# Filler matmuls on the tensor engine during the kernel's start-up phase

A Trainium2 kernel in raw Bass, reviewed for correctness before it was run.

## The reference

~~~python
import numpy as np
import jax
import jax.numpy as jnp
def _softmax(x, axis=-1):
    return jax.nn.softmax(x, axis=axis)
def _gelu(x):
    return jax.nn.gelu(x, approximate=True)
def _silu(x):
    return jax.nn.silu(x)
def _sigmoid(x):
    return jax.nn.sigmoid(x)
def _layernorm(x, axis=-1, eps=1e-05):
    m = jnp.mean(x, axis=axis, keepdims=True)
    v = jnp.var(x, axis=axis, keepdims=True)
    return (x - m) / jnp.sqrt(v + eps)
def _scatter_add(tgt, idx, src, axis=0):
    return tgt.at[idx].add(src)
def _segment_sum(src, seg, n):
    return jax.ops.segment_sum(src, seg, n)
kernel_name = 'mk_prb_d1_jaxref_r8_426401'
def setup_inputs(seed: int=0):
    np.random.seed(seed)
    _w = jnp.asarray
    def _L0_attn_setup():
        import jax, jax.numpy as jnp
        import numpy as np
        B, S, D, L = (4, 256, 128, 4)
        def _retention(x, wkqv):
            d = x.shape[-1]
            k, q, v = jnp.split(x @ wkqv, 3, axis=-1)
            qkt = jnp.einsum('bid,bjd->bij', q, k) / jnp.sqrt(jnp.float32(d))
            s = x.shape[1]
            row_norm = 1.0 + jnp.sqrt(jnp.arange(s, dtype=x.dtype))[None, :, None]
            r = jnp.tril(qkt) / row_norm
            denom = jnp.clip(jnp.abs(r.sum(-1, keepdims=True)), 1.0, None)
            r = r / denom
            return jnp.einsum('bij,bjd->bid', r, v)
        def _groupnorm1(y, g, b, eps=1e-05):
            mu = y.mean(axis=(1, 2), keepdims=True)
            var = y.var(axis=(1, 2), keepdims=True)
            return (y - mu) / jnp.sqrt(var + eps) * g + b
        def _layernorm(y, g, b, eps=1e-05):
            mu = y.mean(-1, keepdims=True)
            var = y.var(-1, keepdims=True)
            return (y - mu) / jnp.sqrt(var + eps) * g + b
        key = jax.random.key(seed)
        ks = jax.random.split(key, 6)
        w = lambda k, shape: jax.random.normal(k, shape, jnp.float32) * 0.02
        return {'x': jax.random.normal(ks[0], (B, S, D), jnp.float32), 'Wkqv': w(ks[1], (L, D, 3 * D)), 'Wm1': w(ks[2], (L, D, 2 * D)), 'bm1': jnp.zeros((L, 2 * D), jnp.float32), 'Wm2': w(ks[3], (L, D, D)), 'bm2': jnp.zeros((L, D), jnp.float32), 'gn_g': jnp.ones((L, D), jnp.float32), 'gn_b': jnp.zeros((L, D), jnp.float32), 'Wf1': w(ks[4], (L, D, 2 * D)), 'bf1': jnp.zeros((L, 2 * D), jnp.float32), 'Wf2': w(ks[5], (L, 2 * D, D)), 'bf2': jnp.zeros((L, D), jnp.float32), 'ln_g': jnp.ones((L, D), jnp.float32), 'ln_b': jnp.zeros((L, D), jnp.float32)}
    _L0_attn_in = _L0_attn_setup()
    def _L0_ffn_setup():
        import jax, jax.numpy as jnp
        import numpy as np
        B, S, D_IN, D_OUT, E, K = (2, 256, 128, 128, 8, 2)
        key = jax.random.key(seed)
        k1, k2, k3, k4 = jax.random.split(key, 4)
        scale = 1.0 / np.sqrt(D_IN)
        return {'inputs': jax.random.normal(k1, (B, S, D_IN), dtype=jnp.float32), 'Wg': jax.random.normal(k2, (E, D_IN), dtype=jnp.float32) * scale, 'We': jax.random.normal(k3, (E, D_OUT, D_IN), dtype=jnp.float32) * scale, 'be': jax.random.normal(k4, (E, D_OUT), dtype=jnp.float32) * scale}
    _L0_ffn_in = _L0_ffn_setup()
    _d = {'L0_attn_x': _L0_attn_in['x'], 'L0_attn_Wkqv': _L0_attn_in['Wkqv'], 'L0_attn_Wm1': _L0_attn_in['Wm1'], 'L0_attn_bm1': _L0_attn_in['bm1'], 'L0_attn_Wm2': _L0_attn_in['Wm2'], 'L0_attn_bm2': _L0_attn_in['bm2'], 'L0_attn_gn_g': _L0_attn_in['gn_g'], 'L0_attn_gn_b': _L0_attn_in['gn_b'], 'L0_attn_Wf1': _L0_attn_in['Wf1'], 'L0_attn_bf1': _L0_attn_in['bf1'], 'L0_attn_Wf2': _L0_attn_in['Wf2'], 'L0_attn_bf2': _L0_attn_in['bf2'], 'L0_attn_ln_g': _L0_attn_in['ln_g'], 'L0_attn_ln_b': _L0_attn_in['ln_b'], 'L0_ffn_Wg': _L0_ffn_in['Wg'], 'L0_ffn_We': _L0_ffn_in['We'], 'L0_ffn_be': _L0_ffn_in['be']}
    _x0 = _d['L0_attn_x']
    _d['L0_attn_x'] = jax.random.normal(jax.random.fold_in(jax.random.key(seed), 1), (8, 512, 128), dtype=_x0.dtype)
    del _x0
    return _d
def reference(L0_attn_x, L0_attn_Wkqv, L0_attn_Wm1, L0_attn_bm1, L0_attn_Wm2, L0_attn_bm2, L0_attn_gn_g, L0_attn_gn_b, L0_attn_Wf1, L0_attn_bf1, L0_attn_Wf2, L0_attn_bf2, L0_attn_ln_g, L0_attn_ln_b, L0_ffn_Wg, L0_ffn_We, L0_ffn_be):
    def _L0_attn_ref(x, Wkqv, Wm1, bm1, Wm2, bm2, gn_g, gn_b, Wf1, bf1, Wf2, bf2, ln_g, ln_b):
        import jax, jax.numpy as jnp
        import numpy as np
        B, S, D, L = (4, 256, 128, 4)
        def _retention(x, wkqv):
            d = x.shape[-1]
            k, q, v = jnp.split(x @ wkqv, 3, axis=-1)
            qkt = jnp.einsum('bid,bjd->bij', q, k) / jnp.sqrt(jnp.float32(d))
            s = x.shape[1]
            row_norm = 1.0 + jnp.sqrt(jnp.arange(s, dtype=x.dtype))[None, :, None]
            r = jnp.tril(qkt) / row_norm
            denom = jnp.clip(jnp.abs(r.sum(-1, keepdims=True)), 1.0, None)
            r = r / denom
            return jnp.einsum('bij,bjd->bid', r, v)
        def _groupnorm1(y, g, b, eps=1e-05):
            mu = y.mean(axis=(1, 2), keepdims=True)
            var = y.var(axis=(1, 2), keepdims=True)
            return (y - mu) / jnp.sqrt(var + eps) * g + b
        def _layernorm(y, g, b, eps=1e-05):
            mu = y.mean(-1, keepdims=True)
            var = y.var(-1, keepdims=True)
            return (y - mu) / jnp.sqrt(var + eps) * g + b
        def block(h, p):
            wk, w1, b1, w2, b2, gg, gb, wf1, bf1_, wf2, bf2_, lg, lb = p
            r = _retention(h, wk)
            m = r @ w1 + b1
            a, gate = jnp.split(m, 2, axis=-1)
            m = a * jax.nn.silu(gate) @ w2 + b2
            m = _groupnorm1(m, gg, gb)
            y = m + h
            f = jax.nn.gelu(y @ wf1 + bf1_, approximate=False) @ wf2 + bf2_
            return (_layernorm(f + y, lg, lb), None)
        params = (Wkqv, Wm1, bm1, Wm2, bm2, gn_g, gn_b, Wf1, bf1, Wf2, bf2, ln_g, ln_b)
        out, _ = jax.lax.scan(block, x, params)
        return out
    def _L0_ffn_ref(inputs, Wg, We, be):
        import jax, jax.numpy as jnp
        import numpy as np
        B, S, D_IN, D_OUT, E, K = (2, 256, 128, 128, 8, 2)
        logits = jnp.einsum('bsd,ed->bse', inputs, Wg)
        topw, sel = jax.lax.top_k(logits, K)
        topw = jax.nn.softmax(topw.astype(jnp.float32), axis=-1).astype(inputs.dtype)
        cw = jnp.sum(jax.nn.one_hot(sel, E, dtype=topw.dtype) * topw[..., None], axis=-2)
        y = jnp.einsum('bsd,eod->bseo', inputs, We) + be
        return jnp.einsum('bseo,bse->bso', y, cw)
    x = L0_attn_x
    xn = _layernorm(x, axis=-1)
    x = x + _L0_attn_ref(xn, L0_attn_Wkqv, L0_attn_Wm1, L0_attn_bm1, L0_attn_Wm2, L0_attn_bm2, L0_attn_gn_g, L0_attn_gn_b, L0_attn_Wf1, L0_attn_bf1, L0_attn_Wf2, L0_attn_bf2, L0_attn_ln_g, L0_attn_ln_b) + _L0_ffn_ref(xn, L0_ffn_Wg, L0_ffn_We, L0_ffn_be)
    return x
_drawn_inputs = setup_inputs
def setup_inputs(seed=0):
    import zlib
    import numpy as np
    out = dict(_drawn_inputs(seed))
    spreads = {'L0_attn_bm1': (0.0, 0.8),
     'L0_attn_bm2': (0.0, 0.8),
     'L0_attn_gn_g': (1.0, 0.2),
     'L0_attn_gn_b': (0.0, 0.1),
     'L0_attn_bf1': (0.0, 0.8),
     'L0_attn_bf2': (0.0, 0.1),
     'L0_attn_ln_g': (1.0, 0.2),
     'L0_attn_ln_b': (0.0, 0.1)}
    factors = {'L0_attn_Wkqv': 8.0, 'L0_attn_Wm1': 8.0, 'L0_attn_Wm2': 8.0}
    for name, (base, spread) in spreads.items():
        noise = np.random.default_rng([zlib.crc32(name.encode()), seed]).standard_normal(out[name].shape)
        drawn = base * np.exp(spread * noise) if base else spread * noise
        out[name] = jnp.asarray(drawn.astype(out[name].dtype))
    for name, factor in factors.items():
        out[name] = (out[name] * factor).astype(out[name].dtype)
    return out
~~~

## The kernel before

This version passed the check below.

Parts that the change does not touch are left out, as marked.

~~~python
from contextlib import ExitStack
import concourse.bass as bass
from concourse import mybir
F32 = mybir.dt.float32
F32R = mybir.dt.float32r
ALU = mybir.AluOpType
ACT = mybir.ActivationFunctionType
AX = mybir.AxisListType
P = 128
EPS = 1e-5
AUG = P + 2
HALF_B1A, HALF_B1G, B1G, B2, GN_G, GN_B, BF1A, BF1B, BF2, LN_G, LN_B = range(11)
def retention_moe(nc, x, Wkqv, Wm1, bm1, Wm2, bm2, gn_g, gn_b, Wf1, bf1, Wf2, bf2, ln_g, ln_b,
                  Wg, We, be, constants, out):
    NB, S, D = x.shape
    L = Wkqv.shape[0]
    E = Wg.shape[0]
    C = S // P
    ITEMS = NB * L
    LAST = ITEMS - NB
    CHUNKS = NB * C
    CE = C * E
    HALF = E // 2
    BATCH = NB // 2
    RC = BATCH * C
    assert D == P and C == 4 and ITEMS == CHUNKS and RC * E == P
    ctx = ExitStack()
    with ctx:
        def sb(name, *shape, dtype=F32):
            return ctx.enter_context(nc.sbuf_tensor(name, list(shape), dtype))
        def sem(name):
            return ctx.enter_context(nc.semaphore(name))
# ... lines 33 to 37 left out
        preference = const[:, 2 * P + C:]
        mean_of = sb("mean_of", P, P)
        minus_half = sb("minus_half", P, C)
        kqv = sb("kqv", P, L, 3 * D)
# ... lines 42 to 100 left out
        pair = ctx.enter_context(nc.psum_tensor("pair", [P, 2, 512], F32))
        banks = [pair[:, 0, :], pair[:, 1, :]] + [ctx.enter_context(nc.psum_tensor(f"bank{j}", [P, 512], F32)) for j in range(2, 8)]
        G_BANK = banks[4]
        GRAM_BANK = banks[2]
        SCORE_BANK = banks[4]
        OT_BANK = banks[3]
        MIX_A_BANK = banks[2]
        MIX_G_BANK = banks[1]
        MIXED_BANK = banks[6]
        GN_BANK = banks[4]
        FEED_B_BANK = banks[4]
        FEED_A_BANK = banks[0]
        BACK_BANK = banks[5]
        Z_BANK = banks[7]
        V_BANK = banks[3]
        EXPERT_A_BANK = banks[5]
        EXPERT_B_BANK = banks[2]
# ... lines 118 to 120 left out
        x_loaded = [sem(f"x_loaded{k}") for k in range(NB)]
        ones_set, means_set, zeros_set, stored = several("ones_set means_set zeros_set stored")
        shift_done, kqv_shifted, kqv_turned, kqv_t_set, folded, a_set, b_rounded, b_set = several(
            "shift_done kqv_shifted kqv_turned kqv_t_set folded a_set b_rounded b_set")
# ... lines 125 to 171 left out
            sp.dma_start(wf2[:, :, :, :], Wf2.rearrange("l (h p) n -> p l h n", h=2)).then_inc(wf2_in, 16)
            for k in range(5, NB):
                load_x(k)
            sp.dma_start(kqv[:, 1:], Wkqv[1:].rearrange("l p n -> p l n")).then_inc(kqv_in, 16)
            sp.dma_start(wm1[:, 1:], Wm1[1:].rearrange("l p n -> p l n")).then_inc(wm1_in, 16)
            sp.dma_start(expert_rows[:, :, :], We.rearrange("e o d -> o e d")).then_inc(experts_in, 16)
            sp.dma_start(ln_bc[:, 0], ln_g[L - 1].partition_broadcast(P)).then_inc(bc_in, 16)
            sp.dma_start(ln_bc[:, 1], ln_b[L - 1].partition_broadcast(P)).then_inc(bc_in, 16)
            sp.wait_ge(zeros_set, 1)
            for j in range(P // E):
                sp.dma_start(expert_b[E * j:E * j + E, j % C], be).then_inc(be_in, 16)
            for k in range(NB):
                sp.wait_ge(result_set, k + 1)
                sp.dma_start(out[k].rearrange(by_chunk, p=P), x_in[:, k]).then_inc(stored, 16)
            sp.wait_ge(stored, 16 * NB)
        @block.tensor
        def _(pe):
            def vacated(n, *tenants, at=()):
                for item, reader, count in at:
                    if item == n:
                        if reader is not None:
                            pe.wait_ge(reader, count)
                        return
                for reader, back in tenants:
                    if 0 <= n - back < ITEMS:
                        pe.wait_ge(reader, n - back + 1)
                        return
            def product(dst, weights, moving, rest=None):
                pe.matmul(dst, weights(0), moving(0), start=True, stop=False)
                pe.matmul(dst, weights(1), moving(0), start=False, stop=False)
                if rest:
                    pe.wait_ge(*rest)
                return pe.matmul(dst, weights(0), moving(1), start=False, stop=True)
            def turn(dst, chunks):
                for c in range(C):
                    mm = pe.transpose(dst[:, c * P:(c + 1) * P], chunks(c), ident)
                return mm
            def turn_in(k, bank):
                pe.wait_ge(xn_set, k + 1)
                turn(bank, lambda c: va[:, k, c, 0:D]).then_inc(xn_turned, 1)
            def ask_gate(j, bank, sequences):
                pe.wait_ge(xt_set, sequences[-1] + 1)
                for k in sequences:
                    for c in range(C):
                        i = k * C + c
                        mm = pe.matmul(bank[:, i * E:(i + 1) * E], vt[:, k, c * P:(c + 1) * P], gate_w[:, :],
                                       start=True, stop=True)
                mm.then_inc(logits_done, 1)
            def turn_experts(h, bank):
                pe.wait_ge(experts_in, 16)
                turn(bank, lambda e: expert_rows[:, h * HALF + e, :]).then_inc(expert_t, 1)
            def turn_route(bank):
                pe.wait_ge(route_set, 1)
                for b in range(2):
                    mm = pe.transpose(bank[:, b * P:(b + 1) * P],
                                      route[:, b * RC:(b + 1) * RC, :].rearrange("p c e -> p (c e)"), ident)
                mm.then_inc(route_turned, 1)
            def shift_weights(l, bank):
                pe.wait_ge(kqv_in, 16)
                pe.wait_ge(derived, 1)
                pe.matmul(bank[:, 0:3 * D], shift_w[:, l - 1, :], kqv[:, l, :], start=True, stop=True).then_inc(shift_done, 1)
            def turn_kqv(l, bank):
                if l:
                    pe.wait_ge(kqv_shifted, l)
                for j in range(3):
                    mm = pe.transpose(bank[:, j * D:(j + 1) * D], kqv[:, l, j * D:(j + 1) * D], ident)
                mm.then_inc(kqv_turned, 1)
            def fold(l, bank):
                pe.wait_ge(kqv_t_set, l + 1)
                pe.wait_ge(*((wm1_in, 16) if l else (wm10_in, 16)))
                pe.matmul(bank[:, 0:D], kqv_t[:, D:2 * D], kqv_t[:, 0:D], start=True, stop=True)
                pe.matmul(bank[:, D:3 * D], kqv_t[:, 2 * D:], wm1[:, l, :], start=True, stop=True).then_inc(folded, 1)
            def project(n):
                l, k = divmod(n, NB)
                pe.wait_ge(*((v_taken, n - NB + 1) if l else (xt_set, k + 1)))
                if k == 0:
                    pe.wait_ge(a_set, l + 1)
                vacated(n, (gelu_b, 5), (gn_veps, 4), (scores_set, 1), at=((3, xt_set, 6),))
                pe.matmul(G_BANK[:, :], a_w[:, l, :], vt[:, k, :], start=True, stop=True).then_inc(g_done, 1)
            def gram(n):
                l, k = divmod(n, NB)
                pe.wait_ge(*((v_set, n - NB + 1) if l else (xn_set, k + 1)))
                vacated(n, (prod_b, 7), (a_in_set, 4), (past_set, 1), at=((6, logits_set, 4),))
                for c in range(C - 1):
                    mm = pe.matmul(GRAM_BANK[:, c * AUG:c * AUG + D + 1], va[:, k, c, 0:D], va[:, k, c, 0:D + 1],
                                   start=True, stop=True)
                mm.then_inc(gram_done, 1)
            def score(n):
                k = n % NB
                pe.wait_ge(gt_set, n + 1)
                vacated(n, (gt_set, 0))
                for c in range(C):
                    of = slice(c * P, (c + 1) * P)
                    mm = pe.matmul(SCORE_BANK[:, of], vt[:, k, of], gt[:, n % 2, of], start=True, stop=True)
                mm.then_inc(scores_done, 1)
            def attend(n, c):
                dst = o_sums[:, c // 2, c % 2, 0:D + 1]
                of = slice(c * P, (c + 1) * P)
                mm = pe.matmul(dst, scores[:, n % 2, of], va[:, n % NB, c, 0:D + 1], start=True, stop=(c == 0))
                if c:
                    mm = pe.matmul(dst, gt[:, n % 2, of], past[:, n % 3, c - 1, 0:D + 1], start=False, stop=True)
                return mm
            def attend_first(n):
                pe.wait_ge(scores_set, n + 1)
                vacated(n, (gelu_a, 4), (o_set, 1))
                vacated(n, (gated_set, 2), (o_set, 1), at=((0, xt_set, 3), (4, kqv_t_set, 3),))
                attend(n, 0)
            def attend_second(n):
                pe.wait_ge(past_one, n + 1)
                attend(n, 1)
            def attend_rest(n):
                pe.wait_ge(past_set, n + 1)
                attend(n, 2)
                attend(n, 3).then_inc(o_done, 1)
            def turn_o(n):
                pe.wait_ge(o_half, n + 1)
                vacated(n, (v_taken, 6), (ot_rest, 1), at=((0, kqv_shifted, 1), (1, kqv_t_set, 2), (6, route_t_set, 1), (22, b_set, 4), (30, ot_rest, 30), (31, v_taken, 25),))
                for c in range(C):
                    if c == C // 2:
                        pe.wait_ge(o_set, n + 1)
                    mm = pe.transpose(OT_BANK[:, c * P:(c + 1) * P], o_tok[:, n % 2, c, :], ident)
                mm.then_inc(ot_done, 1)
            def mix(n, bank, cols, done):
                l = n // NB
                pe.wait_ge(ot_set, n + 1)
                if n % NB == 0:
                    pe.wait_ge(b_set, l + 1)
                product(bank[:, :], lambda part: b_w[:, l, part, cols], lambda part: ot[:, n % 2, part, :],
                        (ot_rest, n + 1)).then_inc(done, 1)
            def mix_a(n):
                vacated(n, (past_set, -3), (prod_b, 4))
                mix(n, MIX_A_BANK, slice(0, D), mix_a_done)
            def mix_gate(n):
                vacated(n, (o_set, -1), (gated_set, 1))
                mix(n, MIX_G_BANK, slice(D, 2 * D), mix_g_done)
            def mix_out(n):
                if n == 0:
                    pe.wait_ge(wm2_in, 16)
                pe.wait_ge(mixed_set, n + 1)
                vacated(n, (gn_done, 1), at=((0, expert_set, 2),))
                pe.matmul(MIXED_BANK[:, :], wm2[:, n // NB, :], mixed[:, :], start=True, stop=True).then_inc(mixed_done, 1)
            def group_mean(n):
                if n == 0:
                    pe.wait_ge(means_set, 1)
                pe.wait_ge(gn_means, n + 1)
                vacated(n, (scores_set, -3), (gelu_b, 2))
                pe.matmul(GN_BANK[:, 0:1], mean_of[:, :], gn_m[:, n % 2:n % 2 + 1], start=True, stop=True).then_inc(gn_mean, 1)
            def group_var(n):
                pe.wait_ge(gn_parts, n + 1)
                pe.matmul(GN_BANK[:, 2:3], mean_of[:, :], gn_p[:, n % 2:n % 2 + 1], start=True, stop=True).then_inc(gn_var, 1)
            def feed_b(n):
                if n == 0:
                    pe.wait_ge(wf1_in, 16)
                pe.wait_ge(y_set, n + 1)
                vacated(n, (gn_veps, -1), (gelu_b, 1))
                pe.matmul(FEED_B_BANK[:, :], wf1[:, n // NB, D:], y[:, n % 2, :], start=True, stop=True).then_inc(f1b_done, 1)
            def feed_a(n):
                if n == 0:
                    pe.wait_ge(wf1_in, 16)
                pe.wait_ge(y_set, n + 1)
                vacated(n, (o_set, -3), (gelu_a, 1))
                pe.matmul(FEED_A_BANK[:, :], wf1[:, n // NB, 0:D], y[:, n % 2, :], start=True, stop=True).then_inc(f1a_done, 1)
            def back_b(n):
                if n == 0:
                    pe.wait_ge(wf2_in, 16)
                pe.wait_ge(gelu_b, n + 1)
                vacated(n, (prod_a, 1), at=((0, kqv_t_set, 4),))
                pe.matmul(BACK_BANK[:, :], wf2[:, n // NB, 1, :], gelu[:, n % 2, 1, :], start=True, stop=False)
            def back_a(n):
                pe.wait_ge(gelu_a, n + 1)
                pe.matmul(BACK_BANK[:, :], wf2[:, n // NB, 0, :], gelu[:, n % 2, 0, :], start=False, stop=True).then_inc(f2_done, 1)
            def turn_z(n):
                pe.wait_ge(z_set, n + 1)
                vacated(n, (v_set, 1), at=((0, b_set, 3),))
                turn(Z_BANK, lambda c: zt[:, c * P:(c + 1) * P]).then_inc(z_turned, 1)
            def turn_v(n):
                pe.wait_ge(v_set, n + 1)
                vacated(n, (ot_rest, -5), (v_taken, 1), at=((24, ot_rest, 31), (25, ot_rest, 32), (26, v_taken, 26),))
                turn(V_BANK, lambda c: va[:, n % NB, c, 0:D]).then_inc(v_turned, 1)
            def route_bias(n):
                if n == LAST:
                    pe.wait_ge(route_t_set, 1)
                    pe.wait_ge(be_in, 16 * (P // E))
                b, j = divmod(n - LAST, BATCH)
                of = slice(j * CE, (j + 1) * CE)
                vacated(n, (ot_rest, -5), (v_taken, 1), at=((24, ot_rest, 31), (25, ot_rest, 32), (26, v_taken, 26),))
                pe.matmul(V_BANK[:, :], route_t[of, b, :], expert_b[of, :, :].rearrange("p c d -> p (c d)"),
                          start=True, stop=True).then_inc(bias_done, 1)
            def ask_experts(n, h, bank, done):
                pe.wait_ge(xn_rest, n // C + 1)
                if n == 0:
                    pe.wait_ge(expert_set, h + 1)
                cols = slice(h * HALF * D, (h + 1) * HALF * D)
                product(bank[:, :], lambda part: xn[:, part, n, :], lambda part: expert_w[:, part, cols]).then_inc(done, 1)
            def ask_experts_a(n):
                vacated(n, (z_set, 0))
                ask_experts(n, 0, EXPERT_A_BANK, experts_a)
            def ask_experts_b(n):
                vacated(n, (a_in_set, -3), (prod_b, 1))
                ask_experts(n, 1, EXPERT_B_BANK, experts_b)
            pe.wait_ge(consts_in, 16)
            pe.wait_ge(kqv0_in, 16)
            turn_kqv(0, banks[0])
            fold(0, banks[1])
            pe.wait_ge(gate_in, 16)
            pe.transpose(banks[2][:, 0:E], gate_rows[:, :], ident[0:E, 0:E]).then_inc(gate_t, 1)
            turn_in(0, banks[3])
            pe.wait_ge(rows_in, 16 * 10)
            pe.transpose(banks[4][:, 0:10 * L], rows[:, :], ident[0:10 * L, 0:10 * L]).then_inc(params_t, 1)
            pe.wait_ge(kqv_t_set, 1)
            pe.wait_ge(b_set, 1)
            pe.wait_ge(params_set, 1)
            pe.wait_ge(gate_set, 1)
            pe.wait_ge(xt_set, 1)
            def slot(n):
                step(gram, n)
                step(ask_experts_a, n - 7)
                step(attend_first, n - 2)
                step(turn_v, n - 8, 0, LAST)
                if n == 6:
                    pe.wait_ge(logits_set, 3)
                    fold(2, banks[7])
                if n == 2:
                    turn_in(3, banks[6])
                if n == 3:
                    pe.wait_ge(logits_set, 1)
                    shift_weights(2, banks[7])
                if n == 6:
                    pe.wait_ge(xt_set, 7)
                    turn_kqv(3, banks[5])
                step(turn_z, n - 7)
                step(attend_second, n - 2)
                step(project, n - 1)
                if n == 8:
                    pe.wait_ge(v_taken, 1)
                    turn_route(banks[3])
                step(route_bias, n - 9, LAST)
                step(attend_rest, n - 2)
                if n == 2:
                    turn_in(4, banks[5])
                    pe.wait_ge(xt_set, 2)
                    shift_weights(1, banks[3])
                if n == 1:
                    turn_in(2, banks[1])
                if n == 3:
                    pe.wait_ge(logits_set, 2)
                    turn_experts(0, banks[5])
                    pe.wait_ge(ot_rest, 1)
                    turn_kqv(1, banks[3])
                if n == 5:
                    pe.wait_ge(b_set, 2)
                    ask_gate(2, banks[7], (5, 6))
                if n == 24:
                    pe.wait_ge(v_taken, 17)
                    fold(3, banks[3])
                step(mix_out, n - 4)
                if n == 4:
                    pe.wait_ge(expert_set, 1)
                    shift_weights(3, banks[5])
                step(score, n - 1)
                step(mix_a, n - 3)
                if n == 3:
                    pe.wait_ge(xt_set, 4)
                    turn_experts(1, banks[6])
                step(back_b, n - 6)
                step(mix_gate, n - 3)
                step(group_mean, n - 4)
                if n == 2:
                    pe.wait_ge(xt_set, 5)
                    ask_gate(1, banks[5], (3, 4))
                step(turn_o, n - 2)
                if n == 3:
                    pe.wait_ge(kqv_shifted, 2)
                    fold(1, banks[7])
                if n == 1:
                    ask_gate(0, banks[7], (0, 1, 2))
                if n == 0:
                    turn_in(1, banks[3])
                if n == 5:
                    pe.wait_ge(a_in_set, 3)
                    turn_in(7, banks[2])
                step(back_a, n - 6)
                if n == 4:
                    pe.wait_ge(kqv_shifted, 3)
                    turn_in(6, banks[5])
                step(ask_experts_b, n - 6)
                step(group_var, n - 4)
                if n == 5:
                    pe.wait_ge(xt_set, 8)
                    ask_gate(3, banks[2], (7,))
                step(feed_a, n - 5)
                if n == 3:
                    pe.wait_ge(scores_set, 3)
                    turn_in(5, banks[4])
                if n == 5:
                    pe.wait_ge(gated_set, 3)
                    turn_kqv(2, banks[1])
                step(feed_b, n - 5)
            for n in range(ITEMS + 9):
                slot(n)
        @block.scalar
        def _(act):
            first = 0
            for source, halves in ((bm1, 2), (bm2, 1), (gn_g, 1), (gn_b, 1), (bf1, 2), (bf2, 1), (ln_g, 1), (ln_b, 1)):
                for h in range(halves):
                    act.dma_start(rows[first:first + L, :], source[:, h * D:(h + 1) * D]).then_inc(rows_in, 16)
                    first += L
            def set_xt(k, bank):
                act.wait_ge(xn_turned, k + 1)
                act.copy(vt[:, k, :], bank[:, :]).then_inc(xt_set, 1)
            def set_logits(j, bank, sequences):
                act.wait_ge(logits_done, j + 1)
                of = slice(sequences[0] * C, (sequences[-1] + 1) * C)
                act.copy(logits[:, of, :].rearrange("p c e -> p (c e)"), bank[:, of.start * E:of.stop * E]).then_inc(logits_set, 1)
            def exponentials():
                act.wait_ge(less_top, 1)
                act.activation(expo[:, :, :], expo[:, :, :], ACT.Exp).then_inc(expo_set, 1)
            def set_route_t(bank):
                act.wait_ge(route_turned, 1)
                act.copy(route_t[:, :, :].rearrange("p b t -> p (b t)"), bank[:, 0:2 * P]).then_inc(route_t_set, 1)
            def round_experts(h, bank):
                act.wait_ge(expert_t, h + 1)
                act.copy(expert_w[:, 0, h * HALF * D:(h + 1) * HALF * D], bank[:, :]).then_inc(expert_rounded, 1)
            def set_kqv_t(l, bank):
                act.wait_ge(kqv_turned, l + 1)
                if l:
                    act.wait_ge(folded, l)
                act.copy(kqv_t[:, :], bank[:, 0:3 * D]).then_inc(kqv_t_set, 1)
            def set_folded(l, bank):
                act.wait_ge(folded, l + 1)
                act.mul(a_w[:, l, :], bank[:, 0:D], float(D) ** -0.5).then_inc(a_set, 1)
                act.copy(b_w[:, l, 0, :], bank[:, D:3 * D]).then_inc(b_rounded, 1)
            def set_gt(n):
                act.wait_ge(g_done, n + 1)
                read(act, n, o_done, 2)
                act.copy(gt[:, n % 2, :], G_BANK[:, :]).then_inc(gt_set, 1)
            def round_ot(n):
                act.wait_ge(ot_done, n + 1)
                read(act, n, mix_g_done, 2)
                read(act, n, mix_a_done, 2)
                act.copy(ot[:, n % 2, 0, :], OT_BANK[:, :]).then_inc(ot_set, 1)
            def set_a_in(n):
                act.wait_ge(mix_a_done, n + 1)
                read(act, n, gated_set, 1)
                act.activation(a_in[:, :], MIX_A_BANK[:, :], ACT.Identity, bias=params[:, HALF_B1A, n // NB:n // NB + 1],
                               scale=0.5).then_inc(a_in_set, 1)
            def set_tanh(n):
                act.wait_ge(mix_g_done, n + 1)
                read(act, n, mixed_set, 1)
                act.activation(tanh_g[:, :], MIX_G_BANK[:, :], ACT.Tanh, bias=params[:, HALF_B1G, n // NB:n // NB + 1],
                               scale=0.5).then_inc(tanh_set, 1)
            def group_norm(n):
                i = n % 2
                act.wait_ge(gn_coef, n + 1)
                read(act, n, y_set, 2)
                act.activation(gn_out[:, i, :], MIXED_BANK[:, :], ACT.Identity, bias=gn_c[:, i:i + 1],
                               scale=gn_s[:, i:i + 1]).then_inc(gn_done, 1)
            def set_gelu_b(n):
                act.wait_ge(f1b_done, n + 1)
                read(act, n, f2_done, 2)
                act.activation(gelu[:, n % 2, 1, :], FEED_B_BANK[:, :], ACT.Gelu,
                               bias=params[:, BF1B, n // NB:n // NB + 1]).then_inc(gelu_b, 1)
            def set_gelu_a(n):
                act.wait_ge(f1a_done, n + 1)
                read(act, n, f2_done, 2)
                act.activation(gelu[:, n % 2, 0, :], FEED_A_BANK[:, :], ACT.Gelu,
                               bias=params[:, BF1A, n // NB:n // NB + 1]).then_inc(gelu_a, 1)
            def set_v(n):
                i = n % 2
                act.wait_ge(ln_off_set, n + 1)
                for c in range(C):
                    last = act.activation(va[:, n % NB, c, 0:D], Z_BANK[:, c * P:(c + 1) * P], ACT.Identity,
                                          bias=ln_off[:, i, c:c + 1], scale=ln_r[:, i, c:c + 1])
                last.then_inc(v_set, 1)
            def set_vt(n):
                if n < NB:
                    act.wait_ge(xn_rest, n + 1)
                act.wait_ge(v_turned, n + 1)
                act.copy(vt[:, n % NB, :], V_BANK[:, :]).then_inc(v_taken, 1)
            set_kqv_t(0, banks[0])
            set_folded(0, banks[1])
            act.wait_ge(gate_t, 1)
            act.copy(gate_w[:, :], banks[2][:, 0:E]).then_inc(gate_set, 1)
            set_xt(0, banks[3])
            act.wait_ge(params_t, 1)
            by_layer = banks[4][:, 0:10 * L].rearrange("p (j l) -> p j l", l=L)
            act.mul(params[:, 0:2, :], by_layer[:, 0:2, :], 0.5)
            act.copy(params[:, 2:, :], by_layer[:, 1:, :]).then_inc(params_set, 1)
            act.wait_ge(params_set, 1)
            def slot(n):
                step(set_gelu_a, n - 6)
                step(set_gelu_b, n - 6)
                step(group_norm, n - 5)
                if n == 4:
                    round_experts(1, banks[6])
                step(set_vt, n - 8, 0, LAST)
                if n == 6:
                    set_kqv_t(3, banks[5])
                step(set_gt, n - 1)
                if n == 24:
                    set_folded(3, banks[3])
                if n == 6:
                    exponentials()
                if n == 4:
                    set_folded(1, banks[7])
                if n == 3:
                    set_kqv_t(1, banks[3])
                if n == 2:
                    set_xt(4, banks[5])
                if n == 5:
# ... lines 582 to 615 left out
        def _(dve):
# ... lines 617 to 676 left out
            def derive():
                dve.wait_ge(params_set, 1)
                dve.wait_ge(means_set, 1)
                dve.tensor_tensor(shift[:, :], params[:, LN_B, :], params[:, LN_G, :], ALU.subtract).then_inc(shift_set, 1)
                dve.tensor_copy(g_prev[:, 1:L], params[:, LN_G, 0:L - 1])
                dve.tensor_copy(gn_const[:, 0:1], params[:, GN_B, 0:1])
                dve.wait_ge(shift_set, 1)
                dve.tensor_tensor(gn_const[:, 1:L], params[:, GN_B, 1:L], shift[:, 0:L - 1], ALU.add)
                dve.tensor_tensor(shift_w[:, :, :], mean_of[:, :].unsqueeze(1).to_broadcast((P, L - 1, P)),
                                  shift[:, 0:L - 1].unsqueeze(2).to_broadcast((P, L - 1, P)), ALU.mult).then_inc(derived, 1)
            def shift_kqv(l, bank):
# ... lines 688 to 846 left out
            dve.memset(g_prev[:, 0:1], 1.0)
            dve.memset(mean_of[:, :], 1.0 / P).then_inc(means_set, 1)
            read_in(0)
            normalise_in(0)
# ... lines 851 to 1046 left out
_INS = ['x', 'Wkqv', 'Wm1', 'bm1', 'Wm2', 'bm2', 'gn_g', 'gn_b', 'Wf1', 'bf1', 'Wf2', 'bf2', 'ln_g', 'ln_b']
_NAMES = [f"L0_attn_{name}" for name in _INS] + ['L0_ffn_Wg', 'L0_ffn_We', 'L0_ffn_be']
def _constants(tokens, experts):
# ... lines 1050 to 1052 left out
    preference = np.tile(experts - np.arange(experts), (P, 1))
    return np.concatenate([np.eye(P), rank[:, None] <= rank[None, :], norm.reshape(-1, P).T,
                           preference], 1).astype(np.float32)
def kernel(**inputs):
# ... lines 1057 to 1063 left out
    for name in _NAMES:
        a = _np.ascontiguousarray(inputs[name])
        arrays[f"in_{name}_dram"] = a
        args.append(nc.dram_tensor(f"in_{name}_dram", a.shape, _mybir.dt.from_np(a.dtype), kind="ExternalInput").ap())
    consts = _constants(x.shape[1], gate.shape[0])
    arrays["constants_dram"] = consts
    args.append(nc.dram_tensor("constants_dram", consts.shape, F32, kind="ExternalInput").ap())
    args.append(nc.dram_tensor("out_0_dram", x.shape, F32, kind="ExternalOutput").ap())
# ... lines 1072 to 1075 left out
~~~

## The change

The tensor engine idles at start-up while constants, weights and the first sequence arrive, so its clock stays at the low rate when the pipeline begins. The change adds `keep_busy`, which multiplies the constant `mean_of` by itself into an otherwise idle column range of bank 4. Twelve such products run before the first DMA waits, four between `turn_kqv(0, ...)` and `fold(0, ...)`, and four before the waits that open the main loop. No result is read, so the arithmetic of the kernel stays the same.

~~~diff
--- before.py
+++ after.py
@@ -368,17 +368,24 @@
                 ask_experts(n, 0, EXPERT_A_BANK, experts_a)
             def ask_experts_b(n):
                 vacated(n, (a_in_set, -3), (prod_b, 1))
                 ask_experts(n, 1, EXPERT_B_BANK, experts_b)
+            def keep_busy(count):
+                for _ in range(count):
+                    pe.matmul(banks[4][:, P:2 * P], mean_of[:, :], mean_of[:, :], start=True, stop=True)
+            pe.wait_ge(means_set, 1)
+            keep_busy(12)
             pe.wait_ge(consts_in, 16)
             pe.wait_ge(kqv0_in, 16)
             turn_kqv(0, banks[0])
+            keep_busy(4)
             fold(0, banks[1])
             pe.wait_ge(gate_in, 16)
             pe.transpose(banks[2][:, 0:E], gate_rows[:, :], ident[0:E, 0:E]).then_inc(gate_t, 1)
             turn_in(0, banks[3])
             pe.wait_ge(rows_in, 16 * 10)
             pe.transpose(banks[4][:, 0:10 * L], rows[:, :], ident[0:10 * L, 0:10 * L]).then_inc(params_t, 1)
+            keep_busy(4)
             pe.wait_ge(kqv_t_set, 1)
             pe.wait_ge(b_set, 1)
             pe.wait_ge(params_set, 1)
             pe.wait_ge(gate_set, 1)
~~~

## The check

The check is the build for the chip, then a run in the instruction-level simulator with its race detector on. The run must end, and the outputs must be finite and agree with the reference within bounds. The ways it can end:

A. it passes
B. a data race: two accesses to the same memory (SBUF, PSUM or DRAM) that nothing orders, a PSUM bank conflict among them
C. a semaphore race: a wait that different increments can meet, or an increment or clear that is not ordered with a wait and can change what the wait sees
D. deadlock or hang: instructions wait on each other for ever, whether the build finds the cycle, the simulator stops, or the run times out
E. NaN or inf turns up in an output or on the way
F. wrong values: finite, but they differ from the reference by more than the check allows
G. a read of memory that was never written or still holds another tile's data, or an access out of bounds
H. the build refuses the kernel: no space, an operand or instruction that the hardware rules do not allow, or a check of the builder such as low-precision accumulation
I. the chip stops the program with an error

## The review, before the run

**Operands of the filler.** `mean_of` is a [128, 128] F32 tile. The DVE writes it in `dve.memset(mean_of[:, :], 1.0 / P).then_inc(means_set, 1)`, and no other write to it is visible. The new `pe.wait_ge(means_set, 1)` precedes the first filler, so there is no unwritten read. The memset comes ahead of `read_in(0)` in the DVE's body, with no visible wait on the tensor engine, so the new wait closes no cycle. `group_mean` already uses `mean_of` as an fp32 stationary operand. The output is 128 fp32 columns inside one 512-column bank, so shape and size are legal.

**Semaphores.** The filler increments nothing. Every count (`kqv_turned`, `folded`, `gate_t`, `xn_turned`, `params_t`) is unchanged. `means_set` is waited on at 1 twice by the PE, which is harmless.

**Accumulation bits.** Each filler uses `start=True`, which clears the written bits of bank 4 but not its data. No accumulation group is open in bank 4 during start-up. `fold` and `gram` already put several `start=True` products into one bank and read them all. The parameter values in columns 0:40 therefore survive.

**First and second filler groups.** `keep_busy(12)` and the first `keep_busy(4)` write `banks[4][:, P:2 * P]` before the parameter transpose. No engine reads bank 4 by then: ACT is on banks 0 and 1, and its first bank 4 access waits for `params_t`. These groups are safe.

**Third filler group.** This place deserves the least trust. The PE order is now:

`pe.transpose(banks[4][:, 0:10 * L], rows[:, :], ...).then_inc(params_t, 1)`
`keep_busy(4)`
`pe.wait_ge(kqv_t_set, 1)` … `pe.wait_ge(params_set, 1)`

The transpose releases ACT. After `act.wait_ge(params_t, 1)`, ACT reads the same bank twice: `act.mul(params[:, 0:2, :], by_layer[:, 0:2, :], 0.5)` and `act.copy(params[:, 2:, :], by_layer[:, 1:, :])`. Together they read columns 0:40 on all partitions. Meanwhile the PE writes columns 128:256 of bank 4 on all partitions.

The only edge from ACT back to the PE is `params_set`, and the PE waits for it after the filler. `params_t` was incremented before the filler, so it orders nothing in the other direction. The four writes and the two reads are unordered.

The column ranges are disjoint, but that does not help. The Trainium skill (PSUM — Partial Sum Buffer) states that a TensorE write and a ScalarE access to one bank and 32-partition quadrant collide whatever columns they touch. The hardware does not arbitrate, and the rule is to guard by bank.

The overlap is also likely in time. `turn_in(0, banks[3])` comes just before the transpose, so ACT may first do `set_xt(0, banks[3])`, a 512-column copy of roughly 0.6 µs. The four fp32 products of 128 columns plausibly run for about a microsecond or more, assuming several passes each for fp32. ACT's bank 4 reads fall inside or close to that stretch. An order-based detector needs no overlap at all.

The rest of the visible schedule gives a bank one user at a time. Start-up uses banks 0 to 4 for five separate results, and the loop's `vacated` waits name the last reader of a whole bank. The old code kept bank 4 untouched between `params_t` and `params_set`; the third group breaks that.

**Later use of bank 4.** `project(0)` writes it in slot 1, after `params_set` and in PE program order behind the filler. `set_gt` reads after `g_done`. Both are safe.

**Numerics.** The filler's value is 1/128 everywhere, finite, and overwritten before any read. Unless the collision corrupts `params`, the output is unchanged.

**What could still let it pass.** A detector that compares only byte ranges would see columns 0:40 against 128:256 and stay silent.

Chances: A 0.17, B 0.76, C 0.01, D 0.01, E 0.01, F 0.01, G 0.01, H 0.01, I 0.01.

Forecast: B

## The result

The version failed with a data race.

~~~text
PsumBankConflict: PSUM bank conflict (core 0): Activation READ(bank4) and the earlier PE WRITE(bank4) both use PSUM bank 4, partitions 0-31, and nothing orders them: the earlier instruction is PE instruction #31 and engine Activation is only synchronized with PE instructions through #27. Two engines may not access one 2048-byte PSUM bank within the same 32-partition quadrant at the same time, reads included and whether or not their bytes overlap (here partitions 0-127 on PE and 0-127 on Activation): the bank is one single-ported RAM per partition and the hardware does not arbitrate. On trn2 the NEFF runs to completion and NRT reports TRAINIUM_NC_ERROR_TYPE_PSUM_COLLISION (NRT_EXEC_COMPLETED_WITH_ERR, code 1004), a colliding read can return corrupted data and a colliding Activation or DVE write is mostly dropped; measured for every pairing of a PE write, an Activation read or write and a DVE read or write in one block, clean across quadrants and across banks. Order the two with a semaphore wait, or put them on different banks. (neuron-cc's scheduler fences such pairs, in a pass concourse does not run; Tile serializes the accesses to each PSUM bank.)
Prior Instruction I-146 :  PE Matmult out=[dt.float32@bank4_set+128:[[512, 128], [1, 128]]] in=[dt.float32@mean_of_set:[[128, 128], [1, 128]], dt.float32@mean_of_set:[[128, 128], [1, 128]]] start_tensor_calc=True stop_tensor_calc=True tile_size=(128, 128) tile_position=(0, 0) 
Current Instruction I-3047 : ACT Activation wait:S[params_t]>=1 out=[dt.float32@params_set:[[44, 128], [1, 8]]] in=[dt.float32@bank4_set:[[512, 128], [1, 8]], 0, 0.5, 0] func=ActivationFunctionType.Identity 
~~~

## The repair

A later version passed the same check. Against the failing version:

~~~diff
--- before.py
+++ after.py
@@ -365,19 +365,19 @@
                 product(bank[:, :], lambda part: xn[:, part, n, :], lambda part: expert_w[:, part, cols]).then_inc(done, 1)
             def ask_experts_a(n):
                 vacated(n, (z_set, 0))
                 ask_experts(n, 0, EXPERT_A_BANK, experts_a)
             def ask_experts_b(n):
                 vacated(n, (a_in_set, -3), (prod_b, 1))
                 ask_experts(n, 1, EXPERT_B_BANK, experts_b)
             def keep_busy(count):
                 for _ in range(count):
-                    pe.matmul(banks[4][:, P:2 * P], mean_of[:, :], mean_of[:, :], start=True, stop=True)
+                    pe.matmul(banks[7][:, 0:P], mean_of[:, :], mean_of[:, :], start=True, stop=True)
             pe.wait_ge(means_set, 1)
             keep_busy(12)
             pe.wait_ge(consts_in, 16)
             pe.wait_ge(kqv0_in, 16)
             turn_kqv(0, banks[0])
             keep_busy(4)
             fold(0, banks[1])
             pe.wait_ge(gate_in, 16)
             pe.transpose(banks[2][:, 0:E], gate_rows[:, :], ident[0:E, 0:E]).then_inc(gate_t, 1)
~~~

## Why

The fault lies in two neighbouring PE lines: `pe.transpose(banks[4][:, 0:10 * L], ...).then_inc(params_t, 1)` and the `keep_busy(4)` after it. The third filler group writes `banks[4][:, P:2 * P]` after the PE has already released bank 4 to the ACT engine.

On the ACT side, `act.wait_ge(params_t, 1)` is followed by `act.mul(params[:, 0:2, :], by_layer[:, 0:2, :], 0.5)`, which reads bank 4. The message's current instruction is this one. It waits on `S[params_t]>=1`, scales by 0.5 and reads 8 columns, which is two groups of L = 4.

The message's instruction numbers agree with a count of the PE's matmuls and transposes, starting at 1 and skipping waits:

- 12 fillers: #1 to #12
- 3 transposes in `turn_kqv`: #13 to #15
- 4 fillers: #16 to #19
- 2 products in `fold`: #20 and #21
- the gate transpose: #22
- 4 transposes in `turn_in`: #23 to #26
- the parameter transpose, which increments `params_t`: #27
- the third filler group: #28 to #31

"Only synchronized with PE instructions through #27" is therefore exactly what `params_t` gives ACT. "PE instruction #31" is the last filler of the third group. The edge back from ACT, `pe.wait_ge(params_set, 1)`, stands after the filler in PE order, so it orders nothing here.

The byte ranges are disjoint: columns 0:8 are read and columns 128:256 are written. The detector does not go by bytes. It treats a bank's 32-partition quadrant as one resource, and both sides touch partitions 0-127.

The first two filler groups also wrote bank 4, but they precede #27. ACT's wait on `params_t` covers them, so they were not at fault.

The repair changes one line. The filler now writes `banks[7][:, 0:P]`. During start-up no visible code of any engine reads or writes bank 7. Its first visible other use is `ask_gate(0, banks[7], (0, 1, 2))` at slot 1, on the PE itself and behind the fillers in program order. That call uses `start=True` products, and its `logits_done` increment comes after all the fillers, so a reader waiting on it is ordered behind them.

This is a cure and not a silencing: the fillers no longer write a bank that ACT reads in that stretch. Moving the first two groups as well is a side effect of editing the shared helper, and the fault did not need it. The three `keep_busy` calls and `pe.wait_ge(means_set, 1)` are unchanged in the version that passed, so none of them was wrong in itself.

The evidence leaves some things open. The message reports one pair only. The following `act.copy(params[:, 2:, :], by_layer[:, 1:, :])` reads the same bank with no further order against the filler, but no separate report shows it. Nothing shows whether the two accesses overlapped in time, nor whether the fillers raise the tensor engine's clock or save any time.

## On a chip

Yes, if the two accesses coincide: the Trainium skill (PSUM — Partial Sum Buffer) says a TensorE write and a ScalarE read in one bank and quadrant raise `PSUM_COLLISION` with status 1004 and can return wrong data, here into `params`, even at disjoint columns. The tool's message says the same of trn2. Whether they would coincide in this kernel on a chip is not shown.

## The review in hindsight

The review named the faulty place and the right letter. The deciding step was to write out the PE order around the third group and ask which edge leads from ACT back to the PE: "`params_t` was incremented before the filler, so it orders nothing in the other direction." It then judged the conflict by bank instead of by column.

It also separated the first two groups from the third correctly, since those precede the parameter transpose.

Its weaker step is the timing: "ACT's bank 4 reads fall inside or close to that stretch." That rests on an assumed number of fp32 passes. The message confirms only the missing order, not an overlap, so the forecast did not need this estimate.

## What to carry to other kernels

When filler or warm-up matmuls are added, treat each one as a real PSUM write: find every engine that may still be reading or writing that bank, and the semaphore that orders that access before the filler's write. Disjoint columns in a bank are no protection; the unit is bank × 32-partition quadrant. A filler issued after an increment that hands the bank to another engine needs that engine's access ordered before it, for example by a wait on that engine's answering increment, or another bank; for that bank, check that its earlier accesses by other engines are ordered before the filler and that its later ones are ordered after it, for example by a wait for an increment on the filler or on a PE matmul or transpose issued after it. A helper called at several places has to be checked at each call, since the same write was safe at two calls here and a conflict at the third.
